# A change to a kernel

A Trainium2 kernel in Tile. Each change is traced through the code before it is run; then its result is given, and at the end why.

## The inputs

From the reference program:

~~~python
kernel_name = 'mk_cond_seq_d4_seqx_r4_8acaa7'
~~~

The reference program's inputs, by name, type and shape:

~~~text
x: float32 [16, 256, 256]
itok_B_0_15: int32 [16]
itok_B_34_63: int32 [16]
fside_Bx16xSxS_0: float32 [16, 16, 256, 256]
itok_B_0_2: int32 [16]
condB_dt: float32 [16]
mask_Bx1xSxS_bk0: bool [16, 1, 256, 256]
L0_cond_down_W: float32 [64, 256]
L0_cond_down_b: float32 [64]
L0_cond_up_W: float32 [256, 64]
L0_cond_up_b: float32 [256]
L0_cond_expert_W: float32 [16, 64, 64]
L0_cond_expert_b: float32 [16, 64]
L0_cond_domain_emb: float32 [16, 64]
L0_cond_ln_gamma: float32 [256]
L0_cond_ln_beta: float32 [256]
L1_cond_W_ada: float32 [256, 512]
L1_cond_b_ada: float32 [512]
L1_cond_Wq: float32 [256, 256]
L1_cond_bq: float32 [256]
L1_cond_Wk: float32 [256, 256]
L1_cond_bk: float32 [256]
L1_cond_Wv: float32 [256, 256]
L1_cond_bv: float32 [256]
L1_cond_Wo: float32 [256, 256]
L1_cond_bo: float32 [256]
L1_cond_W1: float32 [256, 1024]
L1_cond_b1: float32 [1024]
L1_cond_W2: float32 [1024, 256]
L1_cond_b2: float32 [256]
L1_cond_g2: float32 [256]
L1_cond_beta2: float32 [256]
L2_cond_w1_nr: float32 [256, 256]
L2_cond_b1_nr: float32 [256]
L2_cond_w2_nr: float32 [256, 256]
L2_cond_b2_nr: float32 [256]
L2_cond_w1_tsr: float32 [256, 256]
L2_cond_b1_tsr: float32 [256]
L2_cond_w2_tsr: float32 [256, 256]
L2_cond_b2_tsr: float32 [256]
L2_cond_w1_sr: float32 [256, 512]
L2_cond_b1_sr: float32 [512]
L2_cond_w2_sr: float32 [512, 256]
L2_cond_b2_sr: float32 [256]
L2_cond_w3_sr: float32 [256, 256]
L2_cond_b3_sr: float32 [256]
L2_cond_gamma: float32 [256]
L2_cond_beta: float32 [256]
L3_cond_A_grid: float32 [2, 256, 256]
L3_cond_B_grid: float32 [3, 256, 256]
~~~

## The kernel

This version passes the check below. Parts that the changes do not touch are left out, as marked.

~~~python
import math
from contextlib import ExitStack
import numpy as np
import concourse.bass as bass
import concourse.tile as tile
from concourse import mybir
from concourse._compat import with_exitstack
from concourse.masks import make_identity
F32 = mybir.dt.float32
BF16 = mybir.dt.bfloat16
I32 = mybir.dt.int32
U8 = mybir.dt.uint8
AF = mybir.ActivationFunctionType
ALU = mybir.AluOpType
PSUM = bass.MemoryType.PSUM
P = 128
B, S, D = 16, 256, 256
NC = S // P
E, A = 16, 64
H, HD = 16, 16
F = 1024
NF = F // P
EPS = 1e-5
MASKED = -(2.0**100)
TWO_PI = 2.0 * math.pi
def _two_pi_parts():
    parts, rest = [], TWO_PI
    for bits in (11, 11):
        unit = 2.0 ** (math.floor(math.log2(rest)) - bits + 1)
        parts.append(math.floor(rest / unit) * unit)
        rest -= parts[-1]
    return [*parts, float(np.float32(rest))]
def _stencils():
    g = np.zeros((S, S), np.float32)
    h = np.zeros((S, S), np.float32)
    for i in range(1, S - 1):
        g[i, i - 1], g[i, i + 1] = -0.5, 0.5
        h[i, i - 1], h[i, i], h[i, i + 1] = 0.5, -1.0, 0.5
    g[0, :3] = (-1.5, 2.0, -0.5)
    g[S - 1, S - 3 :] = (0.5, -2.0, 1.5)
    h[0, :4] = (1.0, -2.5, 2.0, -0.5)
    h[S - 1, S - 4 :] = (-0.5, 2.0, -2.5, 1.0)
    return np.ascontiguousarray(g.T), np.ascontiguousarray(h.T)
def _columns():
    half = D // 2
    step = np.float32(-math.log(10000.0) / (half - 1))
    c = np.zeros((P, 4), np.float32)
    c[:, 0] = np.exp(np.arange(half, dtype=np.float32) * step)
    even = (np.arange(P) // HD) % 2 == 0
    c[:, 1] = np.where(even, 1.0 / math.sqrt(HD), 0.0)
    c[:, 2] = np.where(even, 0.0, 1.0 / math.sqrt(HD))
    c[:, 3] = np.arange(P)
    return c
COLUMN, COLUMNS = {}, 0
# ... lines 55 to 70 left out
    COLUMN[_name] = (COLUMNS, COLUMNS + _n)
    COLUMNS += _n
class Flow:
    LAG = {"PE": 0.28, "DVE": 0.1, "ACT": 0.1, "POOL": 0.15}
    def __init__(self, banks):
        self.clock = dict.fromkeys(self.LAG, 0.0)
        self.chains = []
        self.after = self.spent = 0.0
        self.free_at = [0.0] * banks
        self.table = None
    def add(self, gen, at, per):
        self.chains.append([gen, (self.after, 1), at, 1.0 / per, None])
    def take(self):
        at = min(self.free_at)
        n = self.free_at.index(at)
        self.after = max(self.after, at)
        self.free_at[n] = math.inf
        return n
    def bank(self, n=1):
        return sorted(self.free_at)[n - 1]
    def use(self, engine, cost, after=0.0):
        end = max(self.clock[engine], self.after, after) + cost
        self.clock[engine] = end
        return end + self.LAG[engine]
    def pe(self, cost, after=0.0):
        self.spent += cost
        return self.use("PE", cost, after)
    def dve(self, cost, after=0.0):
        return self.use("DVE", cost, after)
    def act(self, cost, after=0.0, table=None):
        if table and table != self.table:
            self.table = table
            cost += 1.3
        return self.use("ACT", cost, after)
    def pool(self, cost, after=0.0):
        return self.use("POOL", cost, after)
    def start(self, chain):
        at, n = chain[1]
        return max(at, self.clock["PE"], self.bank(n) if n else 0.0)
    def run(self):
        while self.chains:
            open_ = [c for c in self.chains if c[4] is None or c[4]()]
            assert open_, "no chain can go on"
            now = self.clock["PE"] + 0.05
            ready = [c for c in open_ if self.start(c) <= now]
            if ready:
                c = min(ready, key=lambda c: c[2])
            else:
                c = min(open_, key=lambda c: (self.start(c), c[2]))
            self.after, self.spent = max(c[1][0], self.clock["PE"] if not ready else 0.0), 0.0
            got = next(c[0], None)
            c[2] += self.spent * c[3]
            if got is None:
                self.chains.remove(c)
            elif callable(got):
                c[4] = got
            else:
                c[4] = None
                c[1] = got if isinstance(got, tuple) else (got, 1)
@with_exitstack
def chain_kernel(ctx: ExitStack, tc: tile.TileContext, t: dict, out: bass.AP):
    nc = tc.nc
    ctx.enter_context(tc.manual_schedule())
    BANKS = 7
    flow = Flow(BANKS)
    const = ctx.enter_context(tc.tile_pool(name="const", bufs=1))
    pp = ctx.enter_context(tc.tile_pool(name="ps", bufs=1, space=PSUM))
    def fixed(name, shape, dtype=F32, pool=const):
        return pool.tile(shape, dtype, name=name, tag=name)
    def load(name, src, shape, dtype=F32, engine=None, pool=const):
        got = fixed(name, shape, dtype, pool)
        (engine or nc.scalar).dma_start(out=got, in_=src)
        return got
    def rows(v):
        return v.partition_broadcast(P)
    def chunked(w):
        return w.rearrange("(k p) n -> p k n", p=P)
    numbers = {}
    def misc(name, shape):
        numbers[name] = n = flow.take()
        return pp.tile(shape, F32, name=name, tag=f"m{n}")
    def free(name, at):
        flow.free_at[numbers.pop(name)] = at
        return at
    xp = ctx.enter_context(tc.tile_pool(name="xp", bufs=2))
    side = ctx.enter_context(tc.tile_pool(name="side", bufs=4))
    tok = load("tok", rows(t["tokens"]), [P, 3 * B], I32, nc.sync)
    w_down = load("w_down", chunked(t["down_W"]), [P, NC, A])
    cols = load("cols", t["columns"], [P, COLUMNS])
    def columns(name):
        return cols[:, COLUMN[name][0] : COLUMN[name][1]]
# ... lines 162 to 165 left out
    def load_x(b):
        xs[b] = xp.tile([P, NC, 2 * D], F32, name=f"x{b}", tag="x")
        nc.sync.dma_start(out=xs[b], in_=chunked(t["x"][b]))
# ... lines 169 to 171 left out
    wp = ctx.enter_context(tc.tile_pool(name="wp", bufs=2))
    hp = ctx.enter_context(tc.tile_pool(name="hp", bufs=4))
    w_ada = wp.tile([P, NC, 2 * D], F32, name="w_ada", tag="d_w", bufs=1)
    nc.scalar.dma_start(out=w_ada, in_=chunked(t["W_ada"]))
    smalls = hp.tile([P, NC * S], F32, name="smalls", tag="d_ln", bufs=1)
    used = [0]
    def small(shape=(P, B)):
        n = math.prod(shape[1:])
        got = smalls[:, used[0] : used[0] + n]
        used[0] += n
        return got.rearrange("p (i b) -> p i b", b=B) if len(shape) == 3 else got
# ... lines 183 to 186 left out
    def steer(name, tok, n):
        f = fixed(f"{name}_f", [P, B])
        nc.vector.tensor_copy(f, tok)
        clip = fixed(f"{name}_clip", [P, B])
        nc.vector.tensor_scalar(clip, f, 0.0, float(n - 1), ALU.max, ALU.min)
        clip_i = fixed(f"{name}_clip_i", [P, B], I32)
        nc.vector.tensor_copy(clip_i, clip)
        valid = fixed(f"{name}_valid", [P, B])
        nc.vector.tensor_tensor(valid, clip, f, ALU.is_equal)
        return clip, clip_i, valid
# ... lines 197 to 204 left out
    def load_expert(b):
        e = nc.sync.value_load(e_idx[0:1, b : b + 1], min_val=0, max_val=E - 1)
        w = xp.tile([A, A], F32, name=f"e_w{b}", tag="e_w")
        nc.sync.dma_start(out=w, in_=t["expert_W"][bass.ds(e, 1)].rearrange("e a o -> a (e o)"))
        keep = xp.tile([A, A], F32, name=f"e_k{b}", tag="e_k")
        nc.gpsimd.tensor_scalar(keep, ident[:A, :A], e_keep[:, b : b + 1], None, ALU.mult)
        e_ws[b] = w, keep
    load_expert(0)
    HB = 4
    sides = {}
    def load_side(m):
        b, g = divmod(m, 4)
        sides[m] = side.tile([P, HB * NC, S], F32, name=f"side{b}_{g}", tag="side")
        first = (g // 2) * (H // 2) + g % 2
        for i in range(HB):
            nc.sync.dma_start(
                out=sides[m][:, i * NC : (i + 1) * NC, :],
                in_=t["side"][b, first + 2 * i].rearrange("(c p) k -> p c k", p=P),
            )
# ... lines 224 to 253 left out
    def timestep():
        cosine = angle(0.25, math.pi / 2)
        for i, red in enumerate((sine, cosine)):
            nc.scalar.activation(emb[:, i, :], red, AF.Sin)
        nc.scalar.activation(th, emb, AF.Tanh, scale=0.5)
        flow.dve(1.8)
        flow.act(3.5)
# ... lines 261 to 263 left out
    wq, wk, wv = (w_qkv[:, :, i * D : (i + 1) * D] for i in range(3))
# ... lines 265 to 267 left out
    def load_mask(b):
        m8s[b] = wp.tile([P, NC, S], U8, name=f"m8_{b}", tag="m8", bufs=1)
        nc.sync.dma_start(out=m8s[b], in_=t["mask"][b, 0].rearrange("(c p) k -> p c k", p=P))
    def spread_mask(b):
        negs[b] = wp.tile([P, NC, S], BF16, name=f"neg{b}", tag="neg", bufs=2)
        nc.gpsimd.tensor_scalar(negs[b], m8s.pop(b), MASKED, None, ALU.mult)
        flow.pool(1.6)
# ... lines 275 to 278 left out
    def later(name, src, shape):
        return load(name, src, shape, engine=nc.sync)
    load_side(1)
    wo = later("wo", chunked(t["Wo"]), [P, NC, D])
    load_side(2)
    load_side(3)
    w1 = later("w1", chunked(t["W1"]), [P, NC, F])
    rows_b = later("rows_b", rows(t["rows_b"]), [P, 3 * D + B])
    b2, ln3_g, ln3_b = (rows_b[:, i * D : (i + 1) * D] for i in range(3))
# ... lines 288 to 291 left out
    grids = later("grids", chunked(t["grids"]), [P, NC, 7 * S])
    a0_g, a1_g, b0_g, b1_g, w_g, g_m, h_m = (grids[:, :, i * S : (i + 1) * S] for i in range(7))
    def take_stats(name, src, after):
        mv = xp.tile([P, NC, 2], F32, name=f"mv{name}", tag="mv", bufs=8)
        for c in range(NC):
            st = xp.tile([P, 6], F32, name=f"st{name}_{c}", tag="st", bufs=4)
            nc.vector.bn_stats(st, src[:, c, :])
            nc.vector.bn_aggr(mv[:, c, :], st)
        at = flow.dve(1.0, after)
        rs = xp.tile([P, NC], F32, name=f"rs{name}", tag="rs", bufs=8)
        nc.gpsimd.tensor_scalar(rs, mv[:, :, 1], EPS, None, ALU.add)
        nc.gpsimd.tensor_tensor(rs, rs, inv_sqrt, ALU.pow)
        nb = xp.tile([P, NC], F32, name=f"nb{name}", tag="nb", bufs=8)
        nc.gpsimd.tensor_tensor(nb, mv[:, :, 0], rs, ALU.mult)
        nc.gpsimd.tensor_scalar(nb, nb, -1.0, None, ALU.mult)
        return (mv, rs, nb), flow.pool(1.5, at)
    def normalized(dst, src, stat):
        mv, rs, nb = stat
        if flow.clock["DVE"] <= flow.clock["ACT"]:
            for c in range(NC):
                nc.vector.tensor_scalar(
                    dst[:, c, :], src[:, c, :], mv[:, c, 0:1], rs[:, c : c + 1], ALU.subtract, ALU.mult
                )
            return flow.dve(0.9)
        for c in range(NC):
            nc.scalar.activation(
                dst[:, c, :], src[:, c, :], AF.Identity, bias=nb[:, c : c + 1], scale=rs[:, c : c + 1]
            )
        return flow.act(0.95)
    def normalized_affine(dst, src, stat, gamma, beta, tmp, hurry=False):
        if hurry:
            mv, rs, _ = stat
            for c in range(NC):
                nc.vector.scalar_tensor_tensor(
                    tmp[:, c, :], src[:, c, :], mv[:, c, 0:1], gamma, ALU.subtract, ALU.mult
                )
                nc.vector.scalar_tensor_tensor(
                    dst[:, c, :], tmp[:, c, :], rs[:, c : c + 1], beta, ALU.mult, ALU.add
                )
            return flow.dve(2.1)
        at = normalized(tmp, src, stat)
        both = [P, NC, D]
        nc.gpsimd.tensor_tensor(tmp, tmp, gamma.unsqueeze(1).to_broadcast(both), ALU.mult)
        nc.gpsimd.tensor_tensor(dst, tmp, beta.unsqueeze(1).to_broadcast(both), ALU.add)
        return flow.pool(2.7, at)
    def transposed(ps, src):
        for k in range(NC):
            for c in range(NC):
                nc.tensor.transpose(
                    ps[:, k, c * P : (c + 1) * P], src[:, c, k * P : (k + 1) * P], ident
                )
        return flow.pe(0.44)
    def taken_up(dst, ps, after):
        if flow.clock["DVE"] + 0.7 <= flow.clock["ACT"] + 0.58:
            nc.vector.tensor_copy(dst, ps)
            return flow.dve(0.7, after)
        nc.scalar.copy(dst, ps)
        return flow.act(0.58, after)
    vas = [fixed(f"c_va{i}", [P, NC, H // 2, 4, HD]) for i in range(2)]
    hids = [fixed(f"hid{i}", [A + 1, S]) for i in range(2)]
    for h in hids:
        nc.gpsimd.memset(h[A : A + 1, :], 1.0)
    e_add = fixed("e_add", [A, B])
    ada = fixed("ada", [P, 4, B])
    done = set()
    ready, ys, stats2 = {}, {}, {}
    def expert_bias():
        ps_b = misc("ps_b", [A, B])
        nc.tensor.matmul(ps_b, e_rows[:, :A], e_hot_valid[:E], start=True, stop=False)
        nc.tensor.matmul(ps_b, e_rows[:, A:], e_hot[:E], start=False, stop=True)
        nc.vector.tensor_copy(e_add, ps_b)
        return free("ps_b", flow.dve(0.2, flow.pe(0.5)))
# ... lines 364 to 377 left out
    def prepare():
        for b in range(B):
            w, keep = e_ws.pop(b)
            nc.gpsimd.tensor_scalar(w, w, e_valid[:A, b : b + 1], None, ALU.mult)
            nc.gpsimd.tensor_tensor(w, w, keep, ALU.add)
            flow.pool(0.6)
            xx = xs.pop(b)
            x, xt = xx[:, :, :D], xx[:, :, D:]
            ps_h = misc(f"a_h{b}", [A, S])
            for k in range(NC):
                nc.tensor.matmul(ps_h, w_down[:, k, :], xt[:, k, :], start=k == 0, stop=k == NC - 1)
            h1 = xp.tile([A, S], F32, name=f"a_h1{b}", tag="a_h1", bufs=1)
# ... lines 390 to 400 left out
            nc.tensor.matmul(ps_e, w, h1, start=True, stop=True)
            h2 = hids[b % 2]
            nc.vector.tensor_scalar(h2[:A], ps_e, e_add[:, b : b + 1], None, ALU.add)
            yield free(f"a_e{b}", flow.dve(0.48, flow.pe(0.45)))
            ps_u = misc(f"a_u{b}", [P, NC, D])
            for c in range(NC):
                nc.tensor.matmul(ps_u[:, c, :], h2[:, c * P : (c + 1) * P], up, start=True, stop=True)
# ... lines 408 to 413 left out
            tmp = xp.tile([P, NC, D], F32, name=f"b_tmp{b}", tag="b_tmp", bufs=1)
# ... lines 415 to 419 left out
                for va in vas:
                    nc.gpsimd.memset(va, 0.0)
            yield at, 0
            ln = xp.tile([P, NC, D], F32, name=f"c_ln{b}", tag="c_ln", bufs=1)
            yield normalized(ln, x, stat)
            if b > 2:
                yield lambda: ("finish", b - 3) in done
            ps_t = misc(f"c_t{b}", [P, NC, S])
            at = transposed(ps_t, ln)
            x_t = wp.tile([P, NC, S], F32, name=f"c_xt{b}", tag="c_xt", bufs=3)
            for k in range(NC):
                nc.scalar.activation(
                    x_t[:, k, :],
                    ps_t[:, k, :],
                    AF.Identity,
                    bias=ada[:, 2 + k, b : b + 1],
                    scale=ada[:, k, b : b + 1],
                )
            yield free(f"c_t{b}", flow.act(0.95, at))
            def project(w, name):
                ps = misc(f"{name}{b}", [P, NC, S])
                for m in range(NC):
                    for k in range(NC):
                        nc.tensor.matmul(
                            ps[:, m, :],
                            w[:, k, m * P : (m + 1) * P],
                            x_t[:, k, :],
                            start=k == 0,
                            stop=k == NC - 1,
                        )
                return ps, flow.pe(1.75)
            if b > 1:
                yield lambda: ("scores", 4 * (b - 2) + 3) in done
            ps_q, at = project(wq, "c_q")
            qz = wp.tile([P, 2, NC, S], F32, name=f"c_qz{b}", tag="c_qz")
            for m in range(NC):
                nc.vector.tensor_scalar(
# ... lines 457 to 463 left out
                    bias=bqz[:, m : m + 1],
                    scale=columns("odd"),
                )
            free(f"c_q{b}", flow.act(0.95, flow.dve(1.0, at)))
            yield 0.0
            ps_k, at = project(wk, "c_k")
            k_t = wp.tile([P, NC, S], F32, name=f"c_kt{b}", tag="c_kt")
            for m in range(NC):
                nc.scalar.activation(k_t[:, m, :], ps_k[:, m, :], AF.Identity, bias=bk[:, m : m + 1])
            free(f"c_k{b}", flow.act(0.95, at))
            yield 0.0
            if b > 1:
                yield lambda: ("gather", 4 * (b - 2) + 3) in done
# ... lines 477 to 494 left out
                )
            sums = wp.tile([P, NC, H], F32, name=f"c_sum{b}", tag="c_sum")
            ready[b] = x_t, qz, k_t, va, sums
            at = free(f"c_v{b}", flow.dve(0.75, at))
            done.add(("prepare", b))
            yield at
    QUADS = [(b, half, par) for b in range(B) for half in range(2) for par in range(2)]
    HH = H // 2
    weights, turned, c_ts, ctxs = {}, {}, {}, {}
    PR = 6
    def add_mask(m):
        both = [P, HB, NC * S]
        nc.gpsimd.dma_start(
            out=sides[m].rearrange("p (h c) k -> p h (c k)", h=HB),
            in_=negs[m // 4].rearrange("p c k -> p (c k)").unsqueeze(1).to_broadcast(both),
            accum_op=ALU.add,
        )
        return flow.pool(1.2) + 9.0
    def weigh():
        masked = {}
        at = 0.0
        for m, (b, half, par) in enumerate(QUADS):
# ... lines 517 to 538 left out
            for i in range(4):
# ... lines 540 to 542 left out
                sc = hp.tile([P, NC, S], F32, name=f"c_sc{m}_{i}", tag="c_sc", bufs=2)
                mx = hp.tile([P, NC], F32, name=f"c_mx{m}_{i}", tag="c_mx")
                pr = hp.tile([P, NC, S], F32, name=f"c_pr{m}_{i}", tag="c_pr", bufs=PR)
                for c in range(NC):
# ... lines 547 to 553 left out
                        op1=ALU.min,
                        accum_out=mx[:, c : c + 1],
                    )
                    at = flow.dve(0.37, max(at, masked[m]))
                    nc.scalar.activation(
                        pr[:, c, :],
                        sc[:, c, :],
                        AF.Exp,
                        bias=mx[:, c : c + 1],
                        scale=-1.0,
                        accum_out=sums[:, c, h : h + 1],
                    )
                    out_ = flow.act(0.5, at, "exp")
                free(f"c_s{m}_{i}", at)
                flow.spent += 1.06
                weights[4 * m + i] = pr, out_
# ... lines 570 to 572 left out
                        if to % 4 == 0:
                            spread_mask(to // 4)
                        masked[to] = add_mask(to)
                if i == 3 and m + 4 < len(QUADS):
                    if m % 4 == 0:
                        load_mask(b + 1)
                    load_side(m + 4)
                yield at, 0
    def attend():
        for m, (b, half, par) in enumerate(QUADS):
            for i in range(4):
                n = 4 * m + i
                yield lambda: ("weigh", n) in done
                pr, at = weights.pop(n)
                yield at
                ps_p = misc(f"c_pt{n}", [P, NC, S])
                at = transposed(ps_p, pr)
                p_t = hp.tile([P, NC, S], F32, name=f"c_pts{n}", tag="c_pts", bufs=4)
                at = free(f"c_pt{n}", taken_up(p_t, ps_p, at))
                turned[i] = p_t
                done.add(("turn", n))
            if par == 0 and m >= 2:
                yield lambda: ("divide", m // 2 - 1) in done
            yield at, 0
            if par == 0:
                ctxs[b, half] = pp.tile([P, S], F32, name=f"c_c{b}_{half}", tag="c_c", bufs=1)
            ps_c, va = ctxs[b, half], ready[b][3]
            for k in range(NC):
                for i in range(4):
                    nc.tensor.matmul(
                        ps_c[32 * i : 32 * i + 32, :],
                        va[:, k, 4 * half + i, 2 * par : 2 * par + 2, :].rearrange("p e d -> p (e d)"),
                        turned[i][:, k, :],
                        start=par == 0 and k == 0,
                        stop=par == 1 and k == NC - 1,
                    )
            at = flow.pe(1.06)
            done.add(("gather", m))
            if par == 1:
                flow.add(divide(b, half), -9.0, 1e9)
            yield 0.0, 0
    def divide(b, half):
        x_t, _, _, _, sums = ready[b]
        ps_c = ctxs.pop((b, half))
        rec = hp.tile([P, NC, HH], F32, name=f"c_rec{b}_{half}", tag="c_rec", bufs=2)
        nc.vector.reciprocal(rec, sums[:, :, half * HH : (half + 1) * HH])
        spread = hp.tile([P, NC, HH, HD], F32, name=f"c_spr{b}_{half}", tag="c_spr", bufs=1)
        nc.scalar.copy(spread, rec.unsqueeze(3).to_broadcast([P, NC, HH, HD]))
        yield flow.act(0.45, flow.dve(0.2))
        ps_r = misc(f"c_r{b}_{half}", [P, NC, P])
        for c in range(NC):
            nc.tensor.transpose(ps_r[:, c, :], spread[:, c].rearrange("p h d -> p (h d)"), ident)
        over = hp.tile([P, S], F32, name=f"c_over{b}_{half}", tag="c_over", bufs=1)
        nc.scalar.copy(over, ps_r.rearrange("p c q -> p (c q)"))
        at = free(f"c_r{b}_{half}", flow.act(0.38, flow.pe(0.22)))
        if half == 0:
            c_ts[b] = hp.tile([P, NC, S], F32, name=f"c_cts{b}", tag="c_cts", bufs=1)
        c_t = c_ts[b]
        nc.vector.tensor_tensor(c_t[:, half, :], ps_c, over, ALU.mult)
        done.add(("divide", 2 * b + half))
        yield flow.dve(0.42, at)
        if half == 0:
            return
        ps_o = misc(f"c_o{b}", [P, NC, D])
        for c in range(NC):
            tok_ = slice(c * P, (c + 1) * P)
            for k in range(NC):
# ... lines 640 to 647 left out
                )
        at = flow.pe(2.6)
        del ready[b], c_ts[b]
        y = xp.tile([P, NC, D], F32, name=f"y{b}", tag="y", bufs=3)
        for c in range(NC):
            nc.vector.tensor_tensor(y[:, c, :], ps_o[:, c, :], bo, ALU.add)
        at = free(f"c_o{b}", flow.dve(0.75, at))
        stat, at = take_stats(f"2_{b}", y, at)
        ys[b], stats2[b] = y, (stat, at)
        done.add(("finish", b))
        yield at
    def feed():
        for b in range(B):
            yield lambda: ("finish", b) in done
            stat, at = stats2.pop(b)
            yield at, 0
            y = ys[b]
            ln = hp.tile([P, NC, D], F32, name=f"d_ln{b}", tag="d_ln", bufs=1)
            yield normalized(ln, y, stat)
            ps_t = misc(f"d_t{b}", [P, NC, S])
            at = transposed(ps_t, ln)
            h_t = hp.tile([P, NC, S], F32, name=f"d_ht{b}", tag="d_ht", bufs=1)
            for k in range(NC):
                nc.scalar.activation(
                    h_t[:, k, :], ps_t[:, k, :], AF.Identity, bias=ln2_b[:, k : k + 1], scale=ln2_g[:, k : k + 1]
                )
            for c in range(NC):
                nc.gpsimd.tensor_tensor(y[:, c, :], y[:, c, :], b2, ALU.add)
                flow.pool(0.85)
            yield free(f"d_t{b}", flow.act(0.95, at))
            us = []
            for j in range(NF // 2):
                ps_f = misc(f"d_f{b}_{j}", [P, 2, S])
                th = hp.tile([P, 2, S], F32, name=f"d_th{b}_{j}", tag="d_th", bufs=1)
                z = hp.tile([P, 2, S], F32, name=f"d_z{b}_{j}", tag="d_z", bufs=4)
# ... lines 683 to 690 left out
                            stop=k == NC - 1,
                        )
                at = flow.pe(1.75)
                on_act = flow.clock["DVE"] > flow.clock["ACT"] + 0.5
                for i in range(2):
                    f = 2 * j + i
                    if on_act:
                        nc.scalar.activation(z[:, i, :], ps_f[:, i, :], AF.Identity, bias=b1[:, f : f + 1])
                    else:
                        nc.vector.tensor_scalar(z[:, i, :], ps_f[:, i, :], b1[:, f : f + 1], None, ALU.add)
                at = free(f"d_f{b}_{j}", (flow.act if on_act else flow.dve)(0.96, at))
                nc.scalar.activation(th, z, AF.Tanh, scale=0.851)
                at = flow.act(0.65, at)
                us.append(z)
                yield at, 0
                nc.vector.scalar_tensor_tensor(z, th, 1.0, z, ALU.add, ALU.mult)
                at = flow.dve(0.85, at)
                yield 0.0
            yield at
            for c in range(NC):
# ... lines 711 to 718 left out
                    )
                at = flow.pe(3.45)
                nc.vector.scalar_tensor_tensor(y[:, c, :], ps_o, 0.5, y[:, c, :], ALU.mult, ALU.add)
                at = free(f"d_o{b}_{c}", flow.dve(0.42, at))
                if c:
                    ys[b] = y, at
                    done.add(("feed", b))
# ... lines 726 to 748 left out
    branch = {}
    def load_branch(b):
        ci = nc.sync.value_load(chosen["idx"][0:1, b : b + 1], min_val=0, max_val=2)
        w = wp.tile([P, NC, 2 * D], F32, name=f"d_w{b}", tag="d_w", bufs=1)
        nc.sync.dma_start(
            out=w, in_=t["W_branch"][bass.ds(ci, 1)].rearrange("e (k p) n -> p (e k) n", p=P)
        )
        b_out = wp.tile([P, D], F32, name=f"d_bout{b}", tag="d_bout", bufs=1)
        nc.sync.dma_start(
            out=b_out, in_=t["bl_branch"][bass.ds(ci, 1)].rearrange("e n -> (e n)").partition_broadcast(P)
        )
        branch[b] = w[:, :, :D], w[:, :, D:], b_out
    rim = fixed("rim", [P, 2 * NC, 2, 4])
    INNER, BEFORE, BEHIND = slice(1, S - 1), slice(0, S - 2), slice(2, S)
    def at_ends(g, n):
        return [g[:, :, 0:n], g[:, :, S - n : S]]
    def combine_grids():
        ends_a, ends_b, ends_w, ends_a0 = (at_ends(g, 4) for g in (a1_g, b1_g, w_g, a0_g))
        v = nc.vector
        for e in range(2):
            for i in range(4):
                j = 3 - i if e else i
                to = rim[:, :NC, e, j : j + 1]
                a = (1.5, -2.0, 0.5, 0.0)[i] * (-1.0 if e else 1.0)
                v.tensor_scalar(to, ends_b[e][:, :, j : j + 1], (1.0, -2.5, 2.0, -0.5)[i], None, ALU.mult)
                if a:
                    v.scalar_tensor_tensor(to, ends_a[e][:, :, j : j + 1], a, to, ALU.mult, ALU.add)
                to = rim[:, NC:, e, j : j + 1]
                w = (-1.5, 2.0, -0.5, 0.0)[i] * (-1.0 if e else 1.0)
                v.tensor_scalar(to, ends_w[e][:, :, j : j + 1], w, None, ALU.mult)
                if i == 0:
                    v.tensor_tensor(to, to, ends_a0[e][:, :, j : j + 1], ALU.subtract)
        v.tensor_scalar(w_g, w_g, 0.5, None, ALU.mult)
        nc.gpsimd.tensor_scalar(a0_g, a0_g, -1.0, None, ALU.mult)
        for g in (a1_g, b1_g):
            nc.gpsimd.tensor_scalar(g, g, 0.5, None, ALU.mult)
        v.tensor_tensor(b1_g, b1_g, a1_g, ALU.subtract)
        v.scalar_tensor_tensor(a1_g, a1_g, 2.0, b1_g, ALU.mult, ALU.add)
        flow.dve(6.0)
        flow.pool(5.0)
        return b1_g, a1_g
    def either(dst, a, b, op, after, part=1.0):
        slow = max(flow.clock["POOL"], after) + 1.33 * part
        fast = max(flow.clock["DVE"], after) + 0.62 * part
        if slow <= fast + 2.0:
            nc.gpsimd.tensor_tensor(dst, a, b, op)
            return flow.pool(1.33 * part, after)
        nc.vector.tensor_tensor(dst, a, b, op)
        return flow.dve(0.62 * part, after)
    def end():
        def wide(name):
            return hp.tile([P, NC, S], F32, name=name, tag="g", bufs=8)
        for b in range(B):
            yield lambda: ("feed", b) in done
            if b == 0:
                p_g, m_g = combine_grids()
                load_branch(0)
                c_valid, b1_sel = chosen["valid"], chosen["b1"]
            y, at = ys.pop(b)
# ... lines 808 to 814 left out
            nc.gpsimd.tensor_scalar(b_out, b_out, c_valid[:, b : b + 1], None, ALU.mult)
            for c in range(NC):
                nc.gpsimd.tensor_tensor(y[:, c, :], y[:, c, :], b_out, ALU.add)
                flow.pool(1.25)
            yield at
            hid = [wide(f"d_hid{b}_{j}") for j in range(2)]
            ps_f = misc(f"d_g{b}", [P, 2, S])
            def hidden(j, w):
                for m in range(NC):
                    for k in range(NC):
                        nc.tensor.matmul(
                            ps_f[:, m, :],
                            w[:, k, m * P : (m + 1) * P],
                            x_t[:, k, :],
                            start=k == 0,
                            stop=k == NC - 1,
                        )
                for m in range(NC):
                    bias = b1_sr[:, m : m + 1] if j else b1_sel[:, b, m : m + 1]
                    nc.scalar.activation(hid[j][:, m, :], ps_f[:, m, :], AF.Gelu, bias=bias)
            hidden(0, w_in)
            at = flow.act(0.95, flow.pe(1.75), "gelu")
            with tc.If(named == 2):
                hidden(1, w1_sr)
                for m in range(NC):
# ... lines 840 to 860 left out
                    )
            at = flow.pe(1.75)
            nc.vector.scalar_tensor_tensor(y, ps_o, c_valid[:, b : b + 1], y, ALU.mult, ALU.add)
            at = free(f"d_y{b}", flow.dve(0.75, at))
            stat, at = take_stats(f"3_{b}", y, at)
            if b + 1 < B:
                load_branch(b + 1)
            yield at, 0
            tmp = wide(f"e_tmp{b}")
            f = y
            yield normalized_affine(f, y, stat, ln3_g, ln3_b, tmp, b == B - 1)
# ... lines 872 to 876 left out
            both_ends = xp.tile([P, 2 * NC, 2, 4], F32, name=f"e_rim{b}", tag="e_rim", bufs=1)
# ... lines 878 to 905 left out
            at_b = either(b0, f, b0_g, ALU.mult, 0.0)
            at_t = either(t_[:, :, INNER], t_[:, :, INNER], a0[:, :, INNER], ALU.add, max(at_t, at_a))
            nc.vector.scalar_tensor_tensor(y_, y_, dt[:, b : b + 1], f, ALU.mult, ALU.add)
            flow.dve(0.87, at_y)
            yield max(at_t, at_b)
            o = wide(f"e_o{b}")
            for c in range(NC):
# ... lines 913 to 919 left out
                nc.vector.scalar_tensor_tensor(
                    o[:, c, :], ps_d, dt[:, b : b + 1], y_[:, c, :], ALU.mult, ALU.add
                )
                at = free(f"e_d{b}_{c}", flow.dve(0.48, at))
                if c:
                    nc.scalar.activation(o, o, AF.Relu)
                    flow.act(0.65, at)
                    nc.sync.dma_start(out=out[b].rearrange("(c p) d -> p c d", p=P), in_=o)
                yield 0.0
    flow.add(prepare(), -1.35, 7.95)
    flow.add(weigh(), 0.0, 21.2)
    flow.add(attend(), 0.5, 11.3)
    flow.add(feed(), 1.6, 14.35)
    flow.add(end(), 2.65, 7.8)
    flow.run()
def _arrays(inputs):
    v = {k: np.asarray(a) for k, a in inputs.items()}
    l0, l1, l2, l3 = (
        {k[len(p) :]: a for k, a in v.items() if k.startswith(p)} for p in (f"L{i}_cond_" for i in range(4))
    )
    def cols(a):
        return a.reshape(-1, P).T
    c = np.zeros((P, COLUMNS), np.float32)
    def put(name, a):
        c[:, COLUMN[name][0] : COLUMN[name][1]] = a
    own = _columns()
    for i, n in enumerate(("freq", "even", "odd", "number")):
        put(n, own[:, i : i + 1])
    for n in ("b_ada", "bq", "bk", "b1", "g2", "beta2"):
        put(n, cols(l1[n]))
    put("b1_sr", cols(l2["b1_sr"][D:]))
    put("b2_sr", cols(l2["b2_sr"]))
    put("b1_branch", np.concatenate([cols(a) for a in (l2["b1_nr"], l2["b1_tsr"], l2["b1_sr"][:D])], 1))
    c[:A, COLUMN["down_b"][0]] = l0["down_b"]
    g, h = _stencils()
    a_grid, b_grid = l3["A_grid"], l3["B_grid"]
    arrays = {
        "tokens": np.concatenate([v["itok_B_0_15"], v["itok_B_34_63"], v["itok_B_0_2"]]),
        "x": np.concatenate([v["x"], v["x"].transpose(0, 2, 1)], 2),
        "side": v["fside_Bx16xSxS_0"],
        "mask": v["mask_Bx1xSxS_bk0"],
        "columns": c,
        "down_W": l0["down_W"].T,
        "up": np.concatenate([l0["up_W"].T, l0["up_b"][None]]),
        "expert_W": l0["expert_W"].transpose(0, 2, 1),
        "expert_rows": np.concatenate([l0["expert_b"], l0["domain_emb"]], 1),
        "rows_a": np.concatenate([l0["ln_gamma"], l0["ln_beta"], l1["bv"], l1["bo"]]),
        "rows_b": np.concatenate([l1["b2"], l2["gamma"], l2["beta"], v["condB_dt"]]),
        **{k: l1[k] for k in ("W_ada", "Wo", "W1", "W2")},
        "W_qkv": np.concatenate([l1["Wq"], l1["Wk"], l1["Wv"]], 1),
        "W_branch": np.stack(
            [
                np.concatenate(w, 1)
                for w in (
                    (l2["w1_nr"], l2["w2_nr"]),
                    (l2["w1_tsr"], l2["w2_tsr"]),
                    (l2["w1_sr"][:, :D], l2["w3_sr"]),
                )
            ]
        ),
        "bl_branch": np.stack([l2["b2_nr"], l2["b2_tsr"], l2["b3_sr"]]),
        "w_sr": np.concatenate([l2["w1_sr"][:, D:], l2["w2_sr"]]),
        "grids": np.concatenate([*a_grid, *b_grid, g, h], 1),
    }
    return {k: np.ascontiguousarray(a) for k, a in arrays.items()}
def kernel(**inputs):
# ... lines 986 to 989 left out
    t = {
        k: nc.dram_tensor(f"in_{k}", a.shape, mybir.dt.from_np(a.dtype), kind="ExternalInput").ap()
        for k, a in arrays.items()
    }
    out = nc.dram_tensor("out", (B, S, D), F32, kind="ExternalOutput").ap()
# ... lines 995 to 999 left out
~~~

## The check

Each version is built for the chip and then run in the instruction-level simulator with its race detector on. The run must end, and the outputs must be finite and agree with the reference within bounds. A version can fail by a data race, a semaphore race, a deadlock, NaN or inf, wrong values, a read of memory that it has not written, or a refusal by the build. The simulator fills memory that was never written with NaN and refuses most reads of bytes that still belong to an earlier tile. Tile gives a tile its slot at its first write; tiles of one tag take their slots in the order in which the code first writes them, while other ready work may be reordered; a deadlock over slots is found when the kernel is built. The race detector takes semaphore waits and drains, with what follows from them, as order. Queue order serves between TensorE's matmuls and transposes, except in the row-tile case below; on another engine it does not order a compute instruction's write after an earlier compute instruction's read, whatever the distance. It also counts as data races, when nothing orders them, two engines on one PSUM bank and 32-partition quadrant, reads included; two matmuls from different row tiles of one tiling mode into one bank and quadrant; and two Pool instructions in which different Q7 cores both read or both write the same 16 partitions, the cores being counted from each operand's start partition. A wait on an engine's compute instruction covers its earlier compute instructions. Most reads of SBUF or PSUM bytes last written under another tensor's name are refused, padding included.

## Change 1, to the kernel above

~~~diff
--- before.py
+++ after.py
@@ -71,7 +71,7 @@
     COLUMN[_name] = (COLUMNS, COLUMNS + _n)
     COLUMNS += _n
 class Flow:
-    LAG = {"PE": 0.28, "DVE": 0.1, "ACT": 0.1, "POOL": 0.15}
+    LAG = {"PE": 0.28, "DVE": 0.15, "ACT": 0.15, "POOL": 0.15}
     def __init__(self, banks):
         self.clock = dict.fromkeys(self.LAG, 0.0)
         self.chains = []
@@ -152,8 +152,9 @@
     def free(name, at):
         flow.free_at[numbers.pop(name)] = at
         return at
+    SIDES = 3
     xp = ctx.enter_context(tc.tile_pool(name="xp", bufs=2))
-    side = ctx.enter_context(tc.tile_pool(name="side", bufs=4))
+    side = ctx.enter_context(tc.tile_pool(name="side", bufs=SIDES))
     tok = load("tok", rows(t["tokens"]), [P, 3 * B], I32, nc.sync)
     w_down = load("w_down", chunked(t["down_W"]), [P, NC, A])
     cols = load("cols", t["columns"], [P, COLUMNS])
@@ -281,7 +282,6 @@
     load_side(1)
     wo = later("wo", chunked(t["Wo"]), [P, NC, D])
     load_side(2)
-    load_side(3)
     w1 = later("w1", chunked(t["W1"]), [P, NC, F])
     rows_b = later("rows_b", rows(t["rows_b"]), [P, 3 * D + B])
     b2, ln3_g, ln3_b = (rows_b[:, i * D : (i + 1) * D] for i in range(3))
@@ -292,19 +292,19 @@
     grids = later("grids", chunked(t["grids"]), [P, NC, 7 * S])
     a0_g, a1_g, b0_g, b1_g, w_g, g_m, h_m = (grids[:, :, i * S : (i + 1) * S] for i in range(7))
     def take_stats(name, src, after):
-        mv = xp.tile([P, NC, 2], F32, name=f"mv{name}", tag="mv", bufs=8)
+        mv = xp.tile([P, NC, 2], F32, name=f"mv{name}", tag="mv", bufs=12)
         for c in range(NC):
             st = xp.tile([P, 6], F32, name=f"st{name}_{c}", tag="st", bufs=4)
             nc.vector.bn_stats(st, src[:, c, :])
             nc.vector.bn_aggr(mv[:, c, :], st)
-        at = flow.dve(1.0, after)
-        rs = xp.tile([P, NC], F32, name=f"rs{name}", tag="rs", bufs=8)
+        at = flow.dve(1.06, after)
+        rs = xp.tile([P, NC], F32, name=f"rs{name}", tag="rs", bufs=12)
         nc.gpsimd.tensor_scalar(rs, mv[:, :, 1], EPS, None, ALU.add)
         nc.gpsimd.tensor_tensor(rs, rs, inv_sqrt, ALU.pow)
-        nb = xp.tile([P, NC], F32, name=f"nb{name}", tag="nb", bufs=8)
+        nb = xp.tile([P, NC], F32, name=f"nb{name}", tag="nb", bufs=12)
         nc.gpsimd.tensor_tensor(nb, mv[:, :, 0], rs, ALU.mult)
         nc.gpsimd.tensor_scalar(nb, nb, -1.0, None, ALU.mult)
-        return (mv, rs, nb), flow.pool(1.5, at)
+        return (mv, rs, nb), flow.pool(1.65, at)
     def normalized(dst, src, stat):
         mv, rs, nb = stat
         if flow.clock["DVE"] <= flow.clock["ACT"]:
@@ -312,12 +312,12 @@
                 nc.vector.tensor_scalar(
                     dst[:, c, :], src[:, c, :], mv[:, c, 0:1], rs[:, c : c + 1], ALU.subtract, ALU.mult
                 )
-            return flow.dve(0.9)
+            return flow.dve(0.65)
         for c in range(NC):
             nc.scalar.activation(
                 dst[:, c, :], src[:, c, :], AF.Identity, bias=nb[:, c : c + 1], scale=rs[:, c : c + 1]
             )
-        return flow.act(0.95)
+        return flow.act(0.97)
     def normalized_affine(dst, src, stat, gamma, beta, tmp, hurry=False):
         if hurry:
             mv, rs, _ = stat
@@ -342,11 +342,11 @@
                 )
         return flow.pe(0.44)
     def taken_up(dst, ps, after):
-        if flow.clock["DVE"] + 0.7 <= flow.clock["ACT"] + 0.58:
+        if flow.clock["DVE"] + 0.6 <= flow.clock["ACT"] + 0.56:
             nc.vector.tensor_copy(dst, ps)
-            return flow.dve(0.7, after)
+            return flow.dve(0.6, after)
         nc.scalar.copy(dst, ps)
-        return flow.act(0.58, after)
+        return flow.act(0.56, after)
     vas = [fixed(f"c_va{i}", [P, NC, H // 2, 4, HD]) for i in range(2)]
     hids = [fixed(f"hid{i}", [A + 1, S]) for i in range(2)]
     for h in hids:
@@ -354,7 +354,7 @@
     e_add = fixed("e_add", [A, B])
     ada = fixed("ada", [P, 4, B])
     done = set()
-    ready, ys, stats2 = {}, {}, {}
+    ready, ys, stats2, lns, hts, stats3 = {}, {}, {}, {}, {}, {}
     def expert_bias():
         ps_b = misc("ps_b", [A, B])
         nc.tensor.matmul(ps_b, e_rows[:, :A], e_hot_valid[:E], start=True, stop=False)
@@ -380,7 +380,7 @@
             w, keep = e_ws.pop(b)
             nc.gpsimd.tensor_scalar(w, w, e_valid[:A, b : b + 1], None, ALU.mult)
             nc.gpsimd.tensor_tensor(w, w, keep, ALU.add)
-            flow.pool(0.6)
+            flow.pool(0.85)
             xx = xs.pop(b)
             x, xt = xx[:, :, :D], xx[:, :, D:]
             ps_h = misc(f"a_h{b}", [A, S])
@@ -401,7 +401,7 @@
             nc.tensor.matmul(ps_e, w, h1, start=True, stop=True)
             h2 = hids[b % 2]
             nc.vector.tensor_scalar(h2[:A], ps_e, e_add[:, b : b + 1], None, ALU.add)
-            yield free(f"a_e{b}", flow.dve(0.48, flow.pe(0.45)))
+            yield free(f"a_e{b}", flow.dve(0.4, flow.pe(0.45)))
             ps_u = misc(f"a_u{b}", [P, NC, D])
             for c in range(NC):
                 nc.tensor.matmul(ps_u[:, c, :], h2[:, c * P : (c + 1) * P], up, start=True, stop=True)
@@ -420,12 +420,21 @@
                 for va in vas:
                     nc.gpsimd.memset(va, 0.0)
             yield at, 0
-            ln = xp.tile([P, NC, D], F32, name=f"c_ln{b}", tag="c_ln", bufs=1)
-            yield normalized(ln, x, stat)
+            if b > 1:
+                yield lambda: ("turned", b - 2) in done
+            ln = xp.tile([P, NC, D], F32, name=f"c_ln{b}", tag="c_ln", bufs=2)
+            lns[b] = ln, normalized(ln, x, stat)
+            done.add(("normal", b))
+    def project():
+        for b in range(B):
+            yield lambda: ("normal", b) in done
+            ln, at = lns.pop(b)
+            yield at
             if b > 2:
                 yield lambda: ("finish", b - 3) in done
             ps_t = misc(f"c_t{b}", [P, NC, S])
             at = transposed(ps_t, ln)
+            done.add(("turned", b))
             x_t = wp.tile([P, NC, S], F32, name=f"c_xt{b}", tag="c_xt", bufs=3)
             for k in range(NC):
                 nc.scalar.activation(
@@ -435,8 +444,8 @@
                     bias=ada[:, 2 + k, b : b + 1],
                     scale=ada[:, k, b : b + 1],
                 )
-            yield free(f"c_t{b}", flow.act(0.95, at))
-            def project(w, name):
+            yield free(f"c_t{b}", flow.act(0.9, at))
+            def through(w, name):
                 ps = misc(f"{name}{b}", [P, NC, S])
                 for m in range(NC):
                     for k in range(NC):
@@ -450,7 +459,7 @@
                 return ps, flow.pe(1.75)
             if b > 1:
                 yield lambda: ("scores", 4 * (b - 2) + 3) in done
-            ps_q, at = project(wq, "c_q")
+            ps_q, at = through(wq, "c_q")
             qz = wp.tile([P, 2, NC, S], F32, name=f"c_qz{b}", tag="c_qz")
             for m in range(NC):
                 nc.vector.tensor_scalar(
@@ -464,13 +473,13 @@
                     bias=bqz[:, m : m + 1],
                     scale=columns("odd"),
                 )
-            free(f"c_q{b}", flow.act(0.95, flow.dve(1.0, at)))
+            free(f"c_q{b}", flow.act(0.9, flow.dve(0.91, at)))
             yield 0.0
-            ps_k, at = project(wk, "c_k")
+            ps_k, at = through(wk, "c_k")
             k_t = wp.tile([P, NC, S], F32, name=f"c_kt{b}", tag="c_kt")
             for m in range(NC):
                 nc.scalar.activation(k_t[:, m, :], ps_k[:, m, :], AF.Identity, bias=bk[:, m : m + 1])
-            free(f"c_k{b}", flow.act(0.95, at))
+            free(f"c_k{b}", flow.act(0.73, at))
             yield 0.0
             if b > 1:
                 yield lambda: ("gather", 4 * (b - 2) + 3) in done
@@ -495,7 +504,7 @@
                 )
             sums = wp.tile([P, NC, H], F32, name=f"c_sum{b}", tag="c_sum")
             ready[b] = x_t, qz, k_t, va, sums
-            at = free(f"c_v{b}", flow.dve(0.75, at))
+            at = free(f"c_v{b}", flow.dve(0.67, at))
             done.add(("prepare", b))
             yield at
     QUADS = [(b, half, par) for b in range(B) for half in range(2) for par in range(2)]
@@ -509,7 +518,7 @@
             in_=negs[m // 4].rearrange("p c k -> p (c k)").unsqueeze(1).to_broadcast(both),
             accum_op=ALU.add,
         )
-        return flow.pool(1.2) + 9.0
+        return flow.pool(1.0) + 9.0
     def weigh():
         masked = {}
         at = 0.0
@@ -554,7 +563,7 @@
                         op1=ALU.min,
                         accum_out=mx[:, c : c + 1],
                     )
-                    at = flow.dve(0.37, max(at, masked[m]))
+                    at = flow.dve(0.34, max(at, masked[m]))
                     nc.scalar.activation(
                         pr[:, c, :],
                         sc[:, c, :],
@@ -563,7 +572,7 @@
                         scale=-1.0,
                         accum_out=sums[:, c, h : h + 1],
                     )
-                    out_ = flow.act(0.5, at, "exp")
+                    out_ = flow.act(0.49, at, "exp")
                 free(f"c_s{m}_{i}", at)
                 flow.spent += 1.06
                 weights[4 * m + i] = pr, out_
@@ -573,10 +582,10 @@
                         if to % 4 == 0:
                             spread_mask(to // 4)
                         masked[to] = add_mask(to)
-                if i == 3 and m + 4 < len(QUADS):
-                    if m % 4 == 0:
-                        load_mask(b + 1)
-                    load_side(m + 4)
+                if i == 3 and m % 4 == 0 and b + 1 < B:
+                    load_mask(b + 1)
+                if i == 3 and m + SIDES < len(QUADS):
+                    load_side(m + SIDES)
                 yield at, 0
     def attend():
         for m, (b, half, par) in enumerate(QUADS):
@@ -618,21 +627,23 @@
         nc.vector.reciprocal(rec, sums[:, :, half * HH : (half + 1) * HH])
         spread = hp.tile([P, NC, HH, HD], F32, name=f"c_spr{b}_{half}", tag="c_spr", bufs=1)
         nc.scalar.copy(spread, rec.unsqueeze(3).to_broadcast([P, NC, HH, HD]))
-        yield flow.act(0.45, flow.dve(0.2))
+        yield flow.act(0.39, flow.dve(0.17))
         ps_r = misc(f"c_r{b}_{half}", [P, NC, P])
         for c in range(NC):
             nc.tensor.transpose(ps_r[:, c, :], spread[:, c].rearrange("p h d -> p (h d)"), ident)
         over = hp.tile([P, S], F32, name=f"c_over{b}_{half}", tag="c_over", bufs=1)
         nc.scalar.copy(over, ps_r.rearrange("p c q -> p (c q)"))
-        at = free(f"c_r{b}_{half}", flow.act(0.38, flow.pe(0.22)))
+        at = free(f"c_r{b}_{half}", flow.act(0.39, flow.pe(0.22)))
         if half == 0:
             c_ts[b] = hp.tile([P, NC, S], F32, name=f"c_cts{b}", tag="c_cts", bufs=1)
         c_t = c_ts[b]
         nc.vector.tensor_tensor(c_t[:, half, :], ps_c, over, ALU.mult)
         done.add(("divide", 2 * b + half))
-        yield flow.dve(0.42, at)
+        yield flow.dve(0.34, at)
         if half == 0:
             return
+        if b > 3:
+            yield lambda: ("step", b - 4) in done
         ps_o = misc(f"c_o{b}", [P, NC, D])
         for c in range(NC):
             tok_ = slice(c * P, (c + 1) * P)
@@ -648,15 +659,15 @@
                 )
         at = flow.pe(2.6)
         del ready[b], c_ts[b]
-        y = xp.tile([P, NC, D], F32, name=f"y{b}", tag="y", bufs=3)
+        y = xp.tile([P, NC, D], F32, name=f"y{b}", tag="y", bufs=4)
         for c in range(NC):
             nc.vector.tensor_tensor(y[:, c, :], ps_o[:, c, :], bo, ALU.add)
-        at = free(f"c_o{b}", flow.dve(0.75, at))
+        at = free(f"c_o{b}", flow.dve(0.67, at))
         stat, at = take_stats(f"2_{b}", y, at)
         ys[b], stats2[b] = y, (stat, at)
         done.add(("finish", b))
         yield at
-    def feed():
+    def enter():
         for b in range(B):
             yield lambda: ("finish", b) in done
             stat, at = stats2.pop(b)
@@ -664,17 +675,26 @@
             y = ys[b]
             ln = hp.tile([P, NC, D], F32, name=f"d_ln{b}", tag="d_ln", bufs=1)
             yield normalized(ln, y, stat)
+            if b > 1:
+                yield lambda: ("widen", b - 2) in done
             ps_t = misc(f"d_t{b}", [P, NC, S])
             at = transposed(ps_t, ln)
-            h_t = hp.tile([P, NC, S], F32, name=f"d_ht{b}", tag="d_ht", bufs=1)
+            h_t = hp.tile([P, NC, S], F32, name=f"d_ht{b}", tag="d_ht", bufs=2)
             for k in range(NC):
                 nc.scalar.activation(
                     h_t[:, k, :], ps_t[:, k, :], AF.Identity, bias=ln2_b[:, k : k + 1], scale=ln2_g[:, k : k + 1]
                 )
             for c in range(NC):
                 nc.gpsimd.tensor_tensor(y[:, c, :], y[:, c, :], b2, ALU.add)
-                flow.pool(0.85)
-            yield free(f"d_t{b}", flow.act(0.95, at))
+                flow.pool(0.7)
+            hts[b] = h_t, free(f"d_t{b}", flow.act(0.9, at))
+            done.add(("enter", b))
+    def feed():
+        for b in range(B):
+            yield lambda: ("enter", b) in done
+            h_t, at = hts.pop(b)
+            y = ys[b]
+            yield at
             us = []
             for j in range(NF // 2):
                 ps_f = misc(f"d_f{b}_{j}", [P, 2, S])
@@ -691,6 +711,8 @@
                             stop=k == NC - 1,
                         )
                 at = flow.pe(1.75)
+                if j == NF // 2 - 1:
+                    done.add(("widen", b))
                 on_act = flow.clock["DVE"] > flow.clock["ACT"] + 0.5
                 for i in range(2):
                     f = 2 * j + i
@@ -698,13 +720,13 @@
                         nc.scalar.activation(z[:, i, :], ps_f[:, i, :], AF.Identity, bias=b1[:, f : f + 1])
                     else:
                         nc.vector.tensor_scalar(z[:, i, :], ps_f[:, i, :], b1[:, f : f + 1], None, ALU.add)
-                at = free(f"d_f{b}_{j}", (flow.act if on_act else flow.dve)(0.96, at))
+                at = free(f"d_f{b}_{j}", (flow.act if on_act else flow.dve)(0.75 if on_act else 0.79, at))
                 nc.scalar.activation(th, z, AF.Tanh, scale=0.851)
-                at = flow.act(0.65, at)
+                at = flow.act(0.54, at)
                 us.append(z)
                 yield at, 0
                 nc.vector.scalar_tensor_tensor(z, th, 1.0, z, ALU.add, ALU.mult)
-                at = flow.dve(0.85, at)
+                at = flow.dve(0.62, at)
                 yield 0.0
             yield at
             for c in range(NC):
@@ -719,7 +741,7 @@
                     )
                 at = flow.pe(3.45)
                 nc.vector.scalar_tensor_tensor(y[:, c, :], ps_o, 0.5, y[:, c, :], ALU.mult, ALU.add)
-                at = free(f"d_o{b}_{c}", flow.dve(0.42, at))
+                at = free(f"d_o{b}_{c}", flow.dve(0.34, at))
                 if c:
                     ys[b] = y, at
                     done.add(("feed", b))
@@ -797,11 +819,10 @@
         return flow.dve(0.62 * part, after)
     def end():
         def wide(name):
-            return hp.tile([P, NC, S], F32, name=name, tag="g", bufs=8)
+            return hp.tile([P, NC, S], F32, name=name, tag="h", bufs=3)
         for b in range(B):
             yield lambda: ("feed", b) in done
             if b == 0:
-                p_g, m_g = combine_grids()
                 load_branch(0)
                 c_valid, b1_sel = chosen["valid"], chosen["b1"]
             y, at = ys.pop(b)
@@ -815,7 +836,7 @@
             nc.gpsimd.tensor_scalar(b_out, b_out, c_valid[:, b : b + 1], None, ALU.mult)
             for c in range(NC):
                 nc.gpsimd.tensor_tensor(y[:, c, :], y[:, c, :], b_out, ALU.add)
-                flow.pool(1.25)
+                flow.pool(0.9)
             yield at
             hid = [wide(f"d_hid{b}_{j}") for j in range(2)]
             ps_f = misc(f"d_g{b}", [P, 2, S])
@@ -833,7 +854,7 @@
                     bias = b1_sr[:, m : m + 1] if j else b1_sel[:, b, m : m + 1]
                     nc.scalar.activation(hid[j][:, m, :], ps_f[:, m, :], AF.Gelu, bias=bias)
             hidden(0, w_in)
-            at = flow.act(0.95, flow.pe(1.75), "gelu")
+            at = flow.act(0.75, flow.pe(1.75), "gelu")
             with tc.If(named == 2):
                 hidden(1, w1_sr)
                 for m in range(NC):
@@ -861,10 +882,20 @@
                     )
             at = flow.pe(1.75)
             nc.vector.scalar_tensor_tensor(y, ps_o, c_valid[:, b : b + 1], y, ALU.mult, ALU.add)
-            at = free(f"d_y{b}", flow.dve(0.75, at))
+            at = free(f"d_y{b}", flow.dve(0.78, at))
             stat, at = take_stats(f"3_{b}", y, at)
             if b + 1 < B:
                 load_branch(b + 1)
+            stats3[b] = y, stat, at
+            done.add(("branch", b))
+    def step():
+        def wide(name):
+            return hp.tile([P, NC, S], F32, name=name, tag="g", bufs=8)
+        yield lambda: ("branch", 0) in done
+        p_g, m_g = combine_grids()
+        for b in range(B):
+            yield lambda: ("branch", b) in done
+            y, stat, at = stats3.pop(b)
             yield at, 0
             tmp = wide(f"e_tmp{b}")
             f = y
@@ -906,7 +937,7 @@
             at_b = either(b0, f, b0_g, ALU.mult, 0.0)
             at_t = either(t_[:, :, INNER], t_[:, :, INNER], a0[:, :, INNER], ALU.add, max(at_t, at_a))
             nc.vector.scalar_tensor_tensor(y_, y_, dt[:, b : b + 1], f, ALU.mult, ALU.add)
-            flow.dve(0.87, at_y)
+            flow.dve(0.63, at_y)
             yield max(at_t, at_b)
             o = wide(f"e_o{b}")
             for c in range(NC):
@@ -920,17 +951,21 @@
                 nc.vector.scalar_tensor_tensor(
                     o[:, c, :], ps_d, dt[:, b : b + 1], y_[:, c, :], ALU.mult, ALU.add
                 )
-                at = free(f"e_d{b}_{c}", flow.dve(0.48, at))
+                at = free(f"e_d{b}_{c}", flow.dve(0.4, at))
                 if c:
+                    done.add(("step", b))
                     nc.scalar.activation(o, o, AF.Relu)
-                    flow.act(0.65, at)
+                    flow.act(0.54, at)
                     nc.sync.dma_start(out=out[b].rearrange("(c p) d -> p c d", p=P), in_=o)
                 yield 0.0
-    flow.add(prepare(), -1.35, 7.95)
+    flow.add(prepare(), -1.75, 2.25)
+    flow.add(project(), -0.95, 5.7)
     flow.add(weigh(), 0.0, 21.2)
     flow.add(attend(), 0.5, 11.3)
-    flow.add(feed(), 1.6, 14.35)
-    flow.add(end(), 2.65, 7.8)
+    flow.add(enter(), 1.5, 0.44)
+    flow.add(feed(), 1.7, 13.9)
+    flow.add(end(), 2.8, 3.95)
+    flow.add(step(), 3.5, 3.5)
     flow.run()
 def _arrays(inputs):
     v = {k: np.asarray(a) for k, a in inputs.items()}
~~~

### Trace

**Step 1. The hunks in order.**
- `LAG`: planner numbers only.
- `SIDES = 3`: tag `side` goes from 4 to 3 slots of 8 KiB. The early `load_side(3)` goes.
- `take_stats`: tags `mv`, `rs`, `nb` go from 8 to 12 slots.
- `normalized`, `taken_up`: costs and the DVE/ACT choice.
- Dictionaries `lns`, `hts`, `stats3` are new.
- `prepare` is split. It ends with `done.add(("normal", b))`, and `c_ln` has 2 slots.
- `project()` becomes a chain; the inner helper becomes `through`.
- `weigh`: costs, the `load_mask` condition, `load_side(m + SIDES)`.
- `divide`: costs, a wait on `("step", b - 4)`, `y` with 4 slots.
- `feed` is split into `enter` and `feed`; `d_ht` has 2 slots, gate `("widen", b - 2)`.
- `end`: `wide` uses tag `h` with 3 slots. New chain `step` uses tag `g` with 8 and runs `combine_grids`.
- New `flow.add` calls.

**Step 2. Side slots.** Do three slots suffice? Loads 0, 1 and 2 come first. At m=0, i=3 `load_side(3)` takes the slot of `side0_0`, whose four heads have then been scored. At m=30 load 33 takes the slot of 30. At m=60 load 63 is made; at m=61, 61+3 is not below 64. Could `add_mask(to)` look up an absent tile? During quad m, before i=3, tiles through m+2 exist. The choice of `to` is left out, so a reach of three quads cannot be excluded or shown. A reach of two works.

**Step 3. Mask load.** The old condition at m%4==0 was m+4<64, hence b<15. The new one is `b + 1 < B`, also b<15. The same 15 loads are made.

**Step 4. `c_ln`.** Can ln(b) be written while both slots hold tiles that are still to be read? Before ln(2) the chain waits for `("turned", 0)`, added after `transposed(ps_t, ln)` for batch 0. For b=8 it needs turned 6, and for b=15 turned 13. Every reader of the displaced tile has been emitted. `lns[b]` is set before `("normal", b)`, and project pops it after that gate.

**Step 5. What project reads from prepare.** `x_t`, `ada` and `vas` are outer names or made inside project. The `vas` memset precedes the yield before `("normal", b)`, so for its batch it precedes the writes of V. The last shown read of x is `normalized(ln, x, stat)`, still in prepare. Prepare may now run ahead, and it pops `xs` and `e_ws` at once; the loop calls that load later batches are left out. Had they stood in the left-out part of project, early popping would matter. That remains unseen.

**Step 6. Tiles of project.** `c_xt` has three slots: x_t(3) waits for finish 0, after the output projection of batch 0. `c_qz` and `c_kt` have two: batch b waits for the scores of b-2. The V write waits for gather 4(b-2)+3. These gates moved with their lines. `through` replaces both shown calls, Q and K.

**Step 7. `y` and the new divide gate.** Four slots: y(4) is first written after `("step", 0)`. That flag is added at c=1 in step, after the last `scalar_tensor_tensor` that could depend on f=y. Y(15) needs step 11. The gate closes the y question, but it pauses divide after `c_t` is written and before it is read.

**Step 8. Can the paused divide strand `c_cts`?** Its tag has one slot. Suppose divide(b,1) waits for step(b-4). Attend may pass on, since `("divide", 2b+1)` is already done, and divide(b+1,0) would write c_cts(b+1) before the reads of c_cts(b) are emitted. That would be a slot cycle. Nothing in the gates excludes it, so the planner decides.
 Attend advances 11.3 per batch: 16 transposes at 0.44 plus 4×1.06 = 11.28. It ends batch b near virtual b+1.5, and divide(b+1,0) comes near b+2. Step advances 3.5 per batch and ends b-4 near (b-4)+4.5 = b+0.5. For b=4 that is 4.5 against 5.5 and 6; for b=15 it is 15.5 against 16.5. The margin to the gate is about one whole batch, and 1.5 to the bad write. Upstream, feed(b-4) ends near b-1.3 and end(b-4) near b-0.2, slightly after step's nominal start b-0.5. Step's elementwise latency must fit into the rest. The planner always prefers the lowest progress among ready chains, so a lag is recovered. The hazard is real in form, but the numbers do not reach it.

**Step 9. Circular chain waits.** Divide b waits for step b-4, which needs branch, feed, enter and finish of b-4. Project b needs finish b-3, prepare needs turned b-2, and enter needs widen b-2. Each of these edges goes to an older batch or an earlier stage, so they close no cycle that would hit `assert open_`.

**Step 10. Enter and feed.** h_t(2) waits for widen 0, added after the j=3 matmuls, the last shown readers. d_ln(b) follows the transpose of d_ln(b-1) in the same chain. `ys[b]` is still the bare tile when enter and feed fetch it; feed replaces it by a tuple only before `("feed", b)`. The reuse of `smalls` by d_ln(0) stays behind finish 0.

**Step 11. Tag `h`.** Shown users are the two `hid` tiles. With an x_t made through `wide` there would be three, all dead before the next batch of the same chain. Whether the left-out lines make a fourth is unseen. In step, tag `g` keeps 8 slots with fewer users. `combine_grids` runs before the first step batch; p_g and m_g are local there. stats3 is written before `("branch", b)`.

**Step 12. Statistics.** Step and y gates keep at most four batches between finish and step, with prepare adding one or two live sets: about six against 12 slots. The GpSimd and Vector operands there are all SBUF, unchanged in kind.

**Step 13. PSUM.** Seven `m` tags plus `c_c` make eight banks. Each new chain frees its bank before yielding in the shown code; `enter` frees `d_t` before its flag. The Tile dependencies order engines on a bank.

**Step 14. Space.** Growth in bytes: c_ln 2048, y 2048, d_ht 2048, h 6144, statistics 3×4×32=384, less 8192 for side, net 4480. The pools other than const add up to xp 25984, side 24576, wp 26368, hp 67840, together 144768. Shown and implied constants come to about 65400, so about 210200 against about 208 KiB. Some constants are left out, so the total is tight but not exceeded on these figures.

**Step 15. Weighing.** No certain fault follows from the shown lines. The riskiest new access is the write of the single-slot `c_cts` while divide is paused on `("step", b - 4)`; it is closed by the offsets `flow.add(attend(), 0.5, 11.3)` and `flow.add(step(), 3.5, 3.5)`, not by a gate. After that come the space total and the unseen reach of `to`. The forecast is that the version should pass.

Verdict before the run: it passes the check (chance of passing: 77 in 100).

### Result

The version passed the check.

## Why change 1 passed

A near version deadlocked:

~~~text
DeadlockException: Deadlock detected!
Tile side2_3_1338 (needed by I-1339, InstDMACopy from kernel.py::221) is waiting for a slot of tag 'side' of pool 'side' (bufs=3); all of that tag's slots are held by side2_0_911, side2_1_1077, side2_2_1213.
If the tiles on a line above must be live at the same time, raise bufs= for their tag or give some of them another tag.
  line 1028, in kernel: with tile.TileContext(nc) as tc:
~~~

From that version to this one:

~~~diff
--- before.py
+++ after.py
@@ -283,5 +283,4 @@
     wo = later("wo", chunked(t["Wo"]), [P, NC, D])
     load_side(2)
-    load_side(3)
     w1 = later("w1", chunked(t["W1"]), [P, NC, F])
     rows_b = later("rows_b", rows(t["rows_b"]), [P, 3 * D + B])
@@ -294,5 +293,5 @@
     a0_g, a1_g, b0_g, b1_g, w_g, g_m, h_m = (grids[:, :, i * S : (i + 1) * S] for i in range(7))
     def take_stats(name, src, after):
-        mv = xp.tile([P, NC, 2], F32, name=f"mv{name}", tag="mv", bufs=8)
+        mv = xp.tile([P, NC, 2], F32, name=f"mv{name}", tag="mv", bufs=12)
         for c in range(NC):
             st = xp.tile([P, 6], F32, name=f"st{name}_{c}", tag="st", bufs=4)
@@ -300,8 +299,8 @@
             nc.vector.bn_aggr(mv[:, c, :], st)
         at = flow.dve(1.06, after)
-        rs = xp.tile([P, NC], F32, name=f"rs{name}", tag="rs", bufs=8)
+        rs = xp.tile([P, NC], F32, name=f"rs{name}", tag="rs", bufs=12)
         nc.gpsimd.tensor_scalar(rs, mv[:, :, 1], EPS, None, ALU.add)
         nc.gpsimd.tensor_tensor(rs, rs, inv_sqrt, ALU.pow)
-        nb = xp.tile([P, NC], F32, name=f"nb{name}", tag="nb", bufs=8)
+        nb = xp.tile([P, NC], F32, name=f"nb{name}", tag="nb", bufs=12)
         nc.gpsimd.tensor_tensor(nb, mv[:, :, 0], rs, ALU.mult)
         nc.gpsimd.tensor_scalar(nb, nb, -1.0, None, ALU.mult)
@@ -584,8 +583,8 @@
                             spread_mask(to // 4)
                         masked[to] = add_mask(to)
-                if i == 3 and m + 4 < len(QUADS):
-                    if m % 4 == 0:
-                        load_mask(b + 1)
-                    load_side(m + 4)
+                if i == 3 and m % 4 == 0 and b + 1 < B:
+                    load_mask(b + 1)
+                if i == 3 and m + SIDES < len(QUADS):
+                    load_side(m + SIDES)
                 yield at, 0
     def attend():
@@ -644,4 +643,6 @@
         if half == 0:
             return
+        if b > 3:
+            yield lambda: ("step", b - 4) in done
         ps_o = misc(f"c_o{b}", [P, NC, D])
         for c in range(NC):
@@ -953,4 +954,5 @@
                 at = free(f"e_d{b}_{c}", flow.dve(0.4, at))
                 if c:
+                    done.add(("step", b))
                     nc.scalar.activation(o, o, AF.Relu)
                     flow.act(0.54, at)
~~~

The easiest place to break was the look-ahead on the `side` tag, cut to `bufs=SIDES` with `SIDES = 3`. `load_side(m + SIDES)` stands at `i == 3` of quad m, after that quad's last scoring. The live tiles are then m+1, m+2 and m+3: three for three slots, with `side` m released by readers already emitted. Up front only sides 0, 1 and 2 are loaded.

The near version had three slots but kept the fourth early `load_side(3)` and `load_side(m + 4)`. At m=7 it asks for side 11, `side2_3`, while sides 8, 9 and 10 hold the slots. These are exactly `side2_0`, `side2_1` and `side2_2` in the message. Side 8 is released only by quad 8, whose work comes later in the code.

The message does not name what closes the cycle. Likely something quad 8 needs stands behind the blocked load on the sync queue. That would also explain why the same shortage at `side0_3` was not the one reported.

The deciding rule, from the message and the code: a new tile needs a free slot of its tag, so the prefetch distance must fit the slot count where something that the holders' readers need stands behind the load on its queue. In the kernel before the change, four slots matched `m + 4`. The near version's message does not implicate its other differing lines.

On a chip. No chip run of this version is shown, and a pass in the simulator leaves that open.

The trace in hindsight. Step 2 decided it: it recounted the loads for three slots at m=0, 30, 60 and 61, and all four hold. It did not say that the old reach of four would deadlock. The sums of step 14 recount to 144768 bytes for the four pools and 4480 of growth. Steps 2 (reach of `to`), 5 (loads of later batches), 11 (users of tag `h`) and 14 (constants) rested on left-out lines; the build and run settle them for this version. Step 8's "a lag is recovered" was a guess. The pass shows that the emitted order does not strand `c_cts`, though no gate forbids it.

To carry over. When a change cuts the slots of a prefetched tag, recount both the loads made up front and the look-ahead in the loop, and check that each new load reuses a tile whose last reader is already emitted.
